# A change to a kernel

A Trainium2 kernel in raw Bass. Each change is traced through the code before it is run; then its result is given, and at the end why.

## The inputs

The reference program's inputs, by name, type and shape:

~~~text
x: float32 [50000, 160]
src: int32 [25000]
dst: int32 [25000]
edge_attr_4: float32 [25000, 4]
edge_attr_64: float32 [25000, 64]
node_vec1: float32 [50000, 1]
L0_gnn_Wm_ss: float32 [64, 64]
L0_gnn_Wm_vv: float32 [32, 64]
L0_gnn_Wm_sv: float32 [64, 32]
L0_gnn_Wm_vs: float32 [32, 32]
L0_gnn_Lm_s: float32 [64, 64]
L0_gnn_Lm_v: float32 [32, 32]
L0_gnn_Wu_ss: float32 [64, 64, 64]
L0_gnn_Wu_vv: float32 [32, 32, 64]
L0_gnn_Wu_sv: float32 [64, 32, 32]
L0_gnn_Wu_vs: float32 [32, 64, 32]
L0_gnn_Lu_s: float32 [64, 64]
L0_gnn_Lu_v: float32 [32, 32]
L1_gnn_lin1_ws: float32 [64, 64]
L1_gnn_lin1_wv: float32 [32, 32]
L1_gnn_fc_w1: float32 [64, 64]
L1_gnn_fc_w2: float32 [64, 224]
L1_gnn_sc_ws: float32 [64, 96]
L1_gnn_sc_wv: float32 [32, 32]
L1_gnn_lin2_ws: float32 [96, 96]
L1_gnn_lin2_wv: float32 [128, 32]
~~~

## The kernel

This version passes the check below. Parts that the changes do not touch are left out, as marked.

~~~python
from contextlib import ExitStack
import concourse.bass as bass
from concourse import mybir
import math
P = 125
NP = 128
F32 = mybir.dt.float32
I32 = mybir.dt.int32
ALU = mybir.AluOpType
ACT = mybir.ActivationFunctionType
AX = mybir.AxisListType
S0, V0, D = 64, 32, 160
VD = 3 * V0
# ... lines 14 to 65 left out
def stage_weights(nc, T, W, sem, NT, DR):
    with ExitStack() as ctx, nc.Block() as block:
        loaded, cleared, scaled, eye_added, sel_made, turned, turn_copied, attr_stored, sums_laid = (sem("w_" + n) for n in (
            "loaded", "cleared", "scaled", "eye", "sel_made", "turned", "turn_copied", "attr_stored", "sums_laid"))
# ... lines 70 to 192 left out
        def _(dve):
# ... lines 194 to 202 left out
            dve.wait_ge(scaled, len(scales) + len(moves))
# ... lines 204 to 209 left out
        def _(act):
# ... lines 211 to 214 left out
            for out, ap, c in moves:
                nc.scalar.mul(out, ap, c).then_inc(scaled, 1)
            act.wait_ge(turned, 1)
            for k, (t, n) in enumerate(blocks):
                at = slice(k % 4 * P, (k % 4 + 1) * P)
                nc.scalar.copy(attr[k // 4][0:4 * n, at], ps_attr[k // 4][0:4 * n, at]).then_inc(turn_copied, 1)
            act.wait_ge(turned, 2)
            nc.scalar.copy(T["sum_x"][:, :, :].rearrange("p k w -> p (k w)"), ps_sum[:, 0:64])
            nc.scalar.copy(T["sum_a"][:, :, :].rearrange("p k w -> p (k w)"), ps_sum[:, 64:192]).then_inc(sums_laid, 1)
            act.wait_ge(sums_laid, 1)
            for ap, c in scales:
                nc.scalar.mul(ap, ap, c).then_inc(scaled, 1)
            act.wait_ge(scaled, len(scales) + len(moves))
def stage_nodes0(nc, T, W, sem, N, NT, DR):
# ... lines 229 to 232 left out
    with ExitStack() as ctx:
# ... lines 234 to 266 left out
        with nc.Block() as block:
# ... lines 268 to 308 left out
            def _(dve):
# ... lines 310 to 321 left out
                def scales(turn, b):
# ... lines 323 to 326 left out
                    nc.vector.scalar_tensor_tensor(shift[b][:, :], mv[b][:, :, 0], -1.0, rstd[b][:, :], ALU.mult,
                                                   ALU.mult).then_inc(shift_done, 1)
# ... lines 329 to 353 left out
                in_turns(dve, NRP, CB, (scales, 2, NCH), (stats, 3, NCH), (compare, 0, NRP), (add, 0, NCH), (repeats, -1, NRP))
                dve.wait_ge(rep_done, NRP)
                target = same[0][:, :, :].rearrange("p k q -> p (k q)")[:, 0:2 * NT]
                toward = hit[0][:, :, :].rearrange("p k q -> p (k q)")[:, 0:2 * NT]
                flat = "p k t -> p (k t)"
                nc.vector.tensor_copy(target, T["idx"][:, :, :].rearrange(flat)).then_inc(target_done, 1)
                dve.wait_ge(target_done, 1)
                nc.vector.tensor_scalar(toward, target, -1.0, T["spare"][:, 0:1], ALU.mult, ALU.add).then_inc(target_done, 1)
                dve.wait_ge(target_done, 2)
                nc.vector.tensor_tensor(toward, toward, rep[:, :, :].rearrange(flat), ALU.mult).then_inc(target_done, 1)
                dve.wait_ge(target_done, 3)
                nc.vector.tensor_tensor(T["put"][:, :, :].rearrange(flat), toward, target, ALU.add).then_inc(target_done, 1)
                dve.wait_ge(target_done, 4)
            @block.gpsimd
            def _(pool):
                def mask(turn, b):
                    c = CB * turn + b
                    pool.wait_ge(compared, c + 1)
                    wait_for(pool, rep_done, c - 2, NRP)
                    nc.gpsimd.tensor_tensor(hit[b % 3][:, :, :], same[b % 3][:, :, :], bcast(T["earlier"][:, :], 1, 2 * TPC),
                                            ALU.mult).then_inc(masked, 1)
                def copy_ends(turn, b):
                    c = CB * turn + b
                    pool.wait_ge(h_done, c + 1)
                    wait_for(pool, hT_made, 2 * (c - 1), 2 * NCH)
                    waits_alone(pool, T)
                    nc.gpsimd.tensor_copy(ends[b % 2][:, :, :], ht[b][:, :, 2 * S0:D]).then_inc(ends_copied, 1)
                in_turns(pool, NRP, CB, (mask, 0, NRP), (copy_ends, 2, NCH))
            @block.scalar
            def _(act):
                def root(turn, b):
                    c = CB * turn + b
                    act.wait_ge(var_done, c + 1)
                    if reused(turn):
                        act.wait_ge(rstd_done, c - CB + 1)
                    nc.scalar.activation(std[b][:, :], mv[b][:, :, 1], ACT.Sqrt, bias=T["eps"][:, 0:1]).then_inc(std_done, 1)
                def relu(turn, b):
                    c = CB * turn + b
                    act.wait_ge(shift_done, c + 1)
                    act.wait_ge(h_stored[b], 16 * turn)
                    for r in range(RPC):
                        ins = nc.scalar.activation(ht[b][:, r, :], xt[b][:, r, :], ACT.Relu,
                                                   bias=shift[b][:, r:r + 1], scale=rstd[b][:, r:r + 1])
                    ins.then_inc(h_done, 1)
                def copy(turn, b, h):
                    c = CB * turn + b
                    act.wait_ge(hT_made, 2 * c + h + 1)
                    wait_for(act, lin_made, 4 * (c - 2) + 2 * h + 2, 4 * NCH)
                    nc.scalar.copy(hT[b % 2][h][:, :], ps_h[h][:, 0:4 * NP])
                    nc.scalar.copy(hT_end[b % 2][h][:, :], ps_e[h][:, 0:NP]).then_inc(hT_copied, 1)
                in_turns(act, NCH, CB, (lambda turn, b: copy(turn, b, 0), 1, NCH), (relu, 2, NCH),
                         (lambda turn, b: copy(turn, b, 1), 1, NCH), (root, 3, NCH))
            @block.tensor
            def _(pe):
                def turn_h(turn, b, h):
                    c = CB * turn + b
                    pe.wait_ge(h_done, c + 1)
                    wait_for(pe, hT_copied, 2 * (c - 1) + h + 1, 2 * NCH)
                    for r in range(4):
                        nc.tensor.transpose(ps_h[h][:, r * NP:(r + 1) * NP], ht[b][:, 4 * h + r, 0:2 * S0],
                                            T["ident"][:, :])
                    pe.wait_ge(ends_copied, c + 1)
                    nc.tensor.transpose(ps_e[h][:, 0:NP], ends[b % 2][:, 4 * h:4 * h + 4, :].rearrange("p r d -> p (r d)"),
                                        T["ident"][:, :]).then_inc(hT_made, 1)
                def linear(turn, b, h):
                    c = CB * turn + b
                    pe.wait_ge(hT_copied, 2 * c + h + 1)
                    for q in (2 * h, 2 * h + 1):
                        wait_for(pe, base_added, 4 * (c - 1) + q + 1, 4 * NCH)
                        for r in range(2):
                            m = (2 * q + r) % 4 * NP
                            nc.tensor.matmul(ps_o[q][0:NP, r * D:(r + 1) * D], hT[b % 2][h][:, m:m + NP],
                                             T["w_lin"][:, :], start=(r == 0), stop=False)
                        ends = slice(q % 2 * 2 * VE, (q % 2 + 1) * 2 * VE)
                        nc.tensor.matmul(ps_o[q][0:NP, 0:2 * D].rearrange("p (r d) -> p r d", r=2)[:, :, S0:D],
                                         hT_end[b % 2][h][ends, :],
                                         T["w_lin_end"][ends, :].rearrange("p (r d) -> p r d", r=2),
                                         start=False, stop=True).then_inc(lin_made, 1)
                in_turns(pe, NCH, CB, (lambda turn, b: turn_h(turn, b, 0), 1, NCH), (lambda turn, b: linear(turn, b, 0), 0, NCH),
                         (lambda turn, b: turn_h(turn, b, 1), 1, NCH), (lambda turn, b: linear(turn, b, 1), 0, NCH))
# ... lines 434 to 440 stand in the diff
    NB = {"D": 4, "P": 4}
    LEAD = {"out": -1, "turn": 1, "msg": 1}
    OUT_AFTER = {2: 0, 4: 1, 7: 2, 9: 3}
    TURN_AFTER = {10: 0, 11: 1, 12: 2, 13: 3}
    MSG_AT, P1_USED_AT, P2_AT, ADD_AT = 1, 2, 3, 4
    VV_AT = {0: (0, 1), 1: (2,), 2: (3, 4), 3: (5,), 4: (6, 7), 5: (8,), 6: (9, 10), 7: (11,)}
    RING = [("out", 0), ("out", 1), ("out", 2), ("out", 3), ("turn", 0), ("turn", 1), ("turn", 2), ("turn", 3), ("msg", 0)]
    def ring_at(c, kind, k):
        if isinstance(c, int):
            s, at = c - LEAD[kind], RING.index((kind, k))
            exists = lambda step, part: 0 <= step + LEAD[part[0]] < NG
            return sum(exists(step, part) for step in range(-2, s) for part in RING) + sum(
                exists(s, part) for part in RING[:at])
        first = 1 + LEAD[kind]
        return c * len(RING) + (ring_at(first, kind, k) - first * len(RING))
    def ring_bank(c, b, kind, k):
        if isinstance(c, int):
            return ring_at(c, kind, k) % 2
        return ring_at(2 + b, kind, k) % 2
    def vector_bank(c, b, rest):
        return (ring_bank(c, b, "msg", 0) + 1 - rest) % 2
    ZW = N * AGW // NP // NT
    ag_v = [DR[n][0:N, :].rearrange("n d -> (n d)").rearrange("(p f) -> p f", p=NP) for n in ("agg", "agg_odd")]
    MOST = 1 << 20
    with ExitStack() as ctx:
        def sb(name, shape, dt=F32):
            return ctx.enter_context(nc.sbuf_tensor(name, shape, dt))
        def pb(name):
            return ctx.enter_context(nc.psum_tensor(name, [128, 512], F32))
        rows = [sb(f"e0_rows{b}", [P, TPG, 2, D]) for b in range(2)]
        vec, twin = sb("e0_vec", [P, TPG, 2, VD]), sb("e0_twin", [P, TPG, 2, S0])
        sT = [sb(f"e0_sT{b}", [2 * S0, GE]) for b in range(2)]
        xT_v, aT_v = sb("e0_xT_v", [VD, GE]), sb("e0_aT_v", [VD, GE])
        hT_s, hT_v = sb("e0_hT_s", [2 * S0, GE]), sb("e0_hT_v", [VD, GE])
        far_v, dir_v, turn_v = sb("e0_far_v", [VD, GE]), sb("e0_dir_v", [VD, GE]), sb("e0_turn_v", [VD, GE])
        dist, dirs = sb("e0_dist", [2 * S0, GE]), sb("e0_dirs", [VD, GE])
        x_s, a_s = sb("e0_x_s", [128, 4, GE]), sb("e0_a_s", [128, 8, GE])
        x_v, a_v = sb("e0_x_v", [128, 3, 2, GE]), sb("e0_a_v", [128, 3, 4, GE])
        duo = {e: [sb(f"e0_duo{e}{k}", [128, 2, GE]) for k in range(NB[e])] for e in "DP"}
        prod = [sb(f"e0_prod{k}", [128, 3, GE]) for k in range(3)]
        sums, uT_v = sb("e0_sums", [128, GE]), sb("e0_uT_v", [VD, GE])
        upd, total = sb("e0_upd", [P, TPG, D]), sb("e0_total", [P, TPG, X1W])
        src_rows, same = sb("e0_src_rows", [NP, TPG, P], I32), sb("e0_same", [P, TPG, P])
        ends = [sb(f"e0_ends{b}", [P, 2, TPG], I32) for b in range(2)]
        put = sb("e0_put", [P, TPG], I32)
        zero = sb("e0_zero", [NP, ZW])
        ps_ring = [pb(f"e0_ps_ring{k}") for k in range(2)]
        ps_y = [pb(f"e0_ps_y{k}") for k in range(4)]
        ps_u, ps_r = pb("e0_ps_u"), pb("e0_ps_r")
        gathered = [sem(f"e0_gathered{b}") for b in range(2)]
        (rows_loaded, attr_loaded, ends_copied, put_copied, vec_copied, ring_made, ring_freed, scaled, p1_made, p1_used,
         p2_made, msg_made, made_d, made_p, duo_summed, y_made, y_used, y_summed, u_copied, r_copied, same_made, added,
         zeroed, agg_cleared, stored, scalar_spread, vector_spread) = (
            sem("e0_" + n) for n in (
                "rows_loaded", "attr_loaded", "ends_copied", "put_copied", "vec_copied", "ring_made", "ring_freed", "scaled",
                "p1_made", "p1_used", "p2_made", "msg_made", "made_d", "made_p", "duo_summed", "y_made", "y_used", "y_summed",
                "u_copied", "r_copied", "same_made", "added", "zeroed", "agg_cleared", "stored",
                "scalar_spread", "vector_spread"))
        made = {"D": made_d, "P": made_p}
        def pipeline(eng, step):
            def steps(turn, b):
                def group(lead):
                    c = 2 * turn + b + lead
                    if isinstance(c, int) and not 0 <= c < NG:
                        return None
                    return c, (b + lead) % 2
                step(group(-1), group(0), group(1), group(2))
            for s in range(-2, 4):
                steps(s // 2, s % 2)
            with eng.Fori(2, NG // 2 - 1) as turn:
                steps(turn, 0)
                steps(turn, 1)
            for s in range(NG - 2, NG + 1):
                steps(s // 2, s % 2)
        def duo_buffer(eng, c, q):
            e = BOTH[q]
            n = OF[e].index(q)
            same_buffer = [k for k in range(len(OF[e])) if k % NB[e] == n % NB[e]]
            if n >= NB[e]:
                wait_for(eng, duo_summed, c * len(BOTH) + OF[e][n - NB[e]] + 1, MOST)
# ... lines 521 to 523 left out
        with nc.Block() as block:
            @block.sync
            def _(sp):
                def attributes(c, b):
                    wait_for(sp, p1_used, c, NG)
                    at = bass.ds(c * GE, GE)
                    for i in range(3):
                        sp.dma_start(dirs[i * V0:(i + 1) * V0, :],
                                     DR["ea_t"][i, at].partition_broadcast(V0)).then_inc(attr_loaded, 16)
                    sp.dma_start(dist[:, :], DR["ea_t"][3, at].partition_broadcast(2 * S0)).then_inc(attr_loaded, 16)
                def rows_of(c, b):
                    wait_for(sp, same_made, c, NG)
                    sp.dma_start(src_rows[:, :, :].rearrange("p t q -> p (t q)"),
                                 W["src_rows"][bass.ds(c * GE, GE)].partition_broadcast(NP)).then_inc(rows_loaded, 16)
# ... lines 538 to 541 left out
                def store_x(c, b):
                    sp.wait_ge(ring_freed, ring_at(c, "turn", 1) + 1)
# ... lines 544 to 548 left out
                    sp.dma_start(DR["x_s"][b], sT[b][0:S0, :]).then_inc(stored, 16)
                    sp.dma_start(DR["x_v"][b], xT_v[:, :]).then_inc(stored, 16)
# ... lines 551 to 559 left out
                def store_a_s(c, b):
                    sp.wait_ge(ring_freed, ring_at(c, "msg", 0) + 1)
                    waits_alone(sp, T)
                    sp.dma_start(DR["a_s"][b], sT[b][S0:2 * S0, :]).then_inc(stored, 16)
# ... lines 564 to 614 left out
            def _(pool):
                def indices(c, b):
                    wait_for(pool, ring_made, ring_at(c - 2, "turn", 3) + 1 if not isinstance(c, int) or c >= 2 else 0, MOST)
                    wait_for(pool, vec_copied, c - 1, NG)
                    waits_alone(pool, T)
                    nc.gpsimd.tensor_copy(ends[b][:, :, :], T["idx"][:, :, bass.ds(c * TPG, TPG)]).then_inc(ends_copied, 1)
                    pool.wait_ge(ends_copied, c + 1)
                    waits_alone(pool, T)
                def gather(c, b, j):
                    pool.indirect_dma_start(rows[b][:, j, 0, :], None, DR["h0"],
                                            bass.IndirectOffsetOnAxis(ends[b][:, 0, j:j + 1], 0)).then_inc(gathered[b], 16)
                    pool.indirect_dma_start(rows[b][:, j, 1, :], None, DR["h0"],
                                            bass.IndirectOffsetOnAxis(ends[b][:, 1, j:j + 1], 0)).then_inc(gathered[b], 16)
                def pairs_scalar(c, b, q):
                    if OF["P"][0] == q:
                        pool.wait_ge(scalar_spread, 192 * (c + 1))
                    out = duo_buffer(pool, c, q)
                    k, m = q // 4, q % 4
                    nc.gpsimd.tensor_tensor(out[:, :, :], bcast(x_s[:, k, :], 1, 2), a_s[:, 2 * m:2 * m + 2, :],
                                            ALU.mult).then_inc(made_p, 1)
                def pairs_vector(c, b, q):
                    if OF["P"][NS["P"]] == len(SS) + q:
                        pool.wait_ge(vector_spread, 288 * (c + 1))
                    out = duo_buffer(pool, c, len(SS) + q)
                    i, k, m = q // 4, q % 4 // 2, q % 2
                    nc.gpsimd.tensor_tensor(out[:, :, :], bcast(x_v[:, i, k, :], 1, 2), a_v[:, i, 2 * m:2 * m + 2, :],
                                            ALU.mult).then_inc(made_p, 1)
                def targets(c, b):
                    wait_for(pool, added, 16 * TPG * c, MOST)
                    waits_alone(pool, T)
                    nc.gpsimd.tensor_copy(put[:, :], T["put"][:, 0, bass.ds(c * TPG, TPG)]).then_inc(put_copied, 1)
                    pool.wait_ge(put_copied, c + 1)
                def scatter(c, b, j):
                    pool.wait_ge(ring_freed, ring_at(c, "out", 2 + j // 2) + 1)
                    wait_for(pool, added, 16 * (TPG * c + j), MOST)
                    waits_alone(pool, T)
                    pool.indirect_dma_start(DR["x1"], bass.IndirectOffsetOnAxis(put[:, j:j + 1], 0),
                                            total[:, j, :], None, compute_op=ALU.add).then_inc(added, 16)
                def step(o, c, n, n2):
                    if n2:
                        indices(*n2)
                        for j in range(TPG):
                            gather(*n2, j)
                    if o:
                        targets(*o)
                        scatter(*o, 0)
                    j = 0
                    for q in range(len(VV)):
                        if VV[q] == "P":
                            if c:
                                pairs_vector(*c, q)
                            j += 1
                            if o and j in (2, 4, 6):
                                scatter(*o, j // 2)
                    for q in range(len(SS)):
                        if n and SS[q] == "P":
                            pairs_scalar(*n, q)
                nc.gpsimd.memset(total[:, :, :], 0.0).then_inc(zeroed, 1)
                pool.wait_ge(zeroed, 2)
                pipeline(pool, step)
                pool.wait_ge(added, 16 * NT)
            @block.vector
            def _(dve):
                def compare(c, b):
                    dve.wait_ge(rows_loaded, 16 * (c + 1))
                    mine = T["idx"][:, 0, bass.ds(c * TPG, TPG)]
                    nc.vector.tensor_tensor(same[:, :, :], src_rows[0:P, :, :], bcast(mine, 2, P),
                                            ALU.is_equal).then_inc(same_made, 1)
                def pairs_scalar(c, b, q):
                    if OF["D"][0] == q:
                        dve.wait_ge(scalar_spread, 192 * (c + 1))
                    out = duo_buffer(dve, c, q)
                    k, m = q // 4, q % 4
                    nc.vector.tensor_tensor(out[:, :, :], bcast(x_s[:, k, :], 1, 2), a_s[:, 2 * m:2 * m + 2, :],
                                            ALU.mult).then_inc(made_d, 1)
                def pairs_vector(c, b, q):
                    if OF["D"][NS["D"]] == len(SS) + q:
                        dve.wait_ge(vector_spread, 288 * (c + 1))
                    out = duo_buffer(dve, c, len(SS) + q)
                    i, k, m = q // 4, q % 4 // 2, q % 2
# ... lines 695 to 706 stand in the diff
                def add_message(c, b):
                    dve.wait_ge(p2_made, c + 1)
                    nc.vector.tensor_tensor(aT_v[:, :], ps_ring[vector_bank(c, b, 1)][0:VD, 0:GE], turn_v[:, :], ALU.add).then_inc(msg_made, 1)
                def weigh(c, b, y):
                    dve.wait_ge(y_made, 16 * c + y + 1)
                    wait_for(dve, y_summed, 16 * c + max(0, y - 2), MOST)
                    a, w = y // 2, ps_y[y % 4][:, 0:GE]
                    by = a_v[:, :, a // 2, :] if y % 2 == 0 else x_v[:, :, a // 4, :]
                    nc.vector.tensor_tensor(prod[y % 3][:, :, :], bcast(w, 1, 3), by, ALU.mult).then_inc(y_used, 1)
                def step(o, c, n, n2):
                    if o:
                        compare(*o)
                    if c:
                        for q in range(len(SS)):
                            if SS[q] == "D":
                                pairs_scalar(*c, q)
                    if n:
                        scale(*n)
                    for a in range(8):
                        for q in VV_AT.get(a, ()):
                            if c and VV[q] == "D":
                                pairs_vector(*c, q)
                        if n and a == P1_USED_AT:
                            turn_message(*n)
                        if n and a == ADD_AT:
                            add_message(*n)
                        if c:
                            weigh(*c, 2 * a)
                            weigh(*c, 2 * a + 1)
                nc.vector.memset(zero[:, :], 0.0).then_inc(zeroed, 1)
                pipeline(dve, step)
            @block.scalar
            def _(act):
                def made_in(c, b, kind, k):
                    act.wait_ge(ring_made, ring_at(c, kind, k) + 1)
                    return ps_ring[ring_bank(c, b, kind, k)]
                def order_vec(c, b):
                    act.wait_ge(gathered[b], 64 * (c + 2 - b))
                    nc.scalar.copy(twin[:, :, :, :], bcast(rows[b][:, :, 1, 0:S0], 2, 2))
                    nc.scalar.copy(vec[:, :, :, :].rearrange("p t k (i u) -> p (t k) i u", i=3),
                                   rows[b][:, :, :, S0:D].rearrange("p t k (u i) -> p (t k) i u", i=3)).then_inc(vec_copied, 1)
                def copy_turned(c, b, k):
# ... lines 749 to 756 stand in the diff
                def copy_sums(c, b):
                    act.wait_ge(duo_summed, (c + 1) * len(BOTH))
                    nc.scalar.copy(sums[:, :], ps_u[:, 0:GE]).then_inc(u_copied, 1)
                def copy_vector_sums(c, b):
                    act.wait_ge(y_summed, 16 * (c + 1))
                    nc.scalar.copy(uT_v[:, :], ps_r[0:VD, 0:GE]).then_inc(r_copied, 1)
                def copy_out(c, b, k):
                    x = made_in(c, b, "out", k)
                    h = slice(k % 2 * 2, k % 2 * 2 + 2)
                    if k >= 2:
                        wait_for(act, added, 16 * (TPG * (c - 1) + 2 * (k - 1)), MOST)
                    out = upd[:, h, :] if k < 2 else total[:, h, 0:D]
                    nc.scalar.copy(out, x[0:P, 0:2 * D].rearrange("p (t d) -> p t d", t=2)).then_inc(ring_freed, 1)
                def step(o, c, n, n2):
                    if o:
                        copy_vector_sums(*o)
                    for q in range(len(SS)):
                        if q in OUT_AFTER and o:
                            copy_out(*o, OUT_AFTER[q])
                        if q == 8 and n:
                            order_vec(*n)
                        if q in TURN_AFTER and n:
                            copy_turned(*n, TURN_AFTER[q])
                    if n:
                        copy_message(*n)
                    if c:
                        copy_sums(*c)
                act.wait_ge(zeroed, 2)
                pipeline(act, step)
            @block.tensor
            def _(pe):
                eye = T["ident"][0:P, 0:P]
                def free_in(c, b, kind, k):
                    wait_for(pe, ring_freed, ring_at(c, kind, k) - 1, MOST)
                    return ps_ring[ring_bank(c, b, kind, k)]
                def sum_duo(c, b, q):
                    e = BOTH[q]
                    if q == 0:
                        wait_for(pe, u_copied, c, NG)
                    pe.wait_ge(made[e], c * len(OF[e]) + OF[e].index(q) + 1)
                    x = duo[e][OF[e].index(q) % NB[e]]
                    if q < len(SS):
                        first = 2 * q
                    else:
                        v = q - len(SS)
                        first = 32 + 4 * (v % 4 // 2) + 2 * (v % 2)
                    for n in range(2):
                        half = slice(n * S0, (n + 1) * S0)
                        ins = nc.tensor.matmul(ps_u[half, 0:GE], T["w_pair"][:, first + n, :], x[:, n, :],
                                               start=(q == 0), stop=(q == len(BOTH) - 1))
                    ins.then_inc(duo_summed, 1)
                def turn(c, b, k):
                    if k == 0:
                        pe.wait_ge(vec_copied, c + 1)
                    if k < 2:
                        wait_for(pe, (p1_used, msg_made)[k], c, NG)
                    x = free_in(c, b, "turn", k)
                    waits_alone(pe, T)
                    for j in range(TPG):
                        if k % 2:
                            ins = nc.tensor.transpose(x[0:VD, j * P:(j + 1) * P], vec[:, j, k // 2, :], eye)
                        elif k:
                            ins = nc.tensor.transpose(x[0:2 * S0, j * P:(j + 1) * P],
                                                      twin[:, j, :, :].rearrange("p k u -> p (k u)"), eye)
                        else:
                            ins = nc.tensor.transpose(x[0:S0, j * P:(j + 1) * P], rows[b][:, j, 0, 0:S0], eye)
                    ins.then_inc(ring_made, 1)
                def message(c, b):
                    pe.wait_ge(scaled, c + 1)
                    x = free_in(c, b, "msg", 0)
                    waits_alone(pe, T)
                    ws, wv = T["w_msg_s"], T["w_msg_v"]
                    nc.tensor.matmul(x[S0:2 * S0, 0:GE], ws[:, 0:S0], hT_s[:, :], start=True, stop=False)
                    nc.tensor.matmul(x[S0:2 * S0, 0:GE], wv[:, 0:S0], dir_v[:, :], start=False, stop=True).then_inc(ring_made, 1)
                    pe.wait_ge(ring_freed, ring_at(c, "msg", 0))
                    nc.tensor.matmul(ps_ring[vector_bank(c, b, 0)][0:VD, 0:GE], ws[0:S0, S0:S0 + VD], hT_s[0:S0, :], start=True,
                                     stop=True).then_inc(p1_made, 1)
                def message_rest(c, b):
                    pe.wait_ge(p1_used, c + 1)
                    pe.wait_ge(ring_freed, ring_at(c, "msg", 0) + 1)
                    x, wv = ps_ring[vector_bank(c, b, 1)], T["w_msg_v"]
                    nc.tensor.matmul(x[0:VD, 0:GE], wv[:, S0:S0 + VD], far_v[:, :], start=True, stop=False)
                    nc.tensor.matmul(x[0:VD, 0:GE], wv[:, S0 + VD:S0 + 2 * VD], hT_v[:, :], start=False,
                                     stop=True).then_inc(p2_made, 1)
                def vector_weights(c, b, a):
                    wait_for(pe, y_used, 16 * c + 2 * a - 2, MOST)
                    for y, part in ((2 * a, slice(0, S0)), (2 * a + 1, slice(S0, 2 * S0))):
                        nc.tensor.matmul(ps_y[y % 4][:, 0:GE], T["w_vec"][part, a, :], sT[b][part, :], start=True,
                                         stop=True).then_inc(y_made, 1)
                def sum_vector(c, b, y):
# ... lines 847 to 851 left out
                    for i in range(3):
                        ins = nc.tensor.matmul(ps_r[32 * i:32 * i + 32, 0:GE], w, prod[y % 3][:, i, :], start=(y == 0),
                                               stop=(y == 15))
                    ins.then_inc(y_summed, 1)
                def out_rows(c, b, k):
# ... lines 857 to 866 left out
                    ins.then_inc(ring_made, 1)
                def sum_tiles(c, b, k):
                    if k == 2:
                        pe.wait_ge(same_made, c + 1)
                    pe.wait_ge(ring_freed, ring_at(c, "out", k - 2) + 1)
# ... lines 872 to 875 left out
                    ins.then_inc(ring_made, 1)
                def step(o, c, n, n2):
                    for q in range(len(SS)):
# ... lines 879 to 889 left out
                    for a in range(8):
                        if c and a < 7:
                            vector_weights(*c, a + 1)
                        for q in VV_AT.get(a, ()):
                            if c:
                                sum_duo(*c, len(SS) + q)
# ... lines 896 to 906 left out
def stage_edges1(nc, T, W, sem, NT, DR):
    NGR = NT // TPG
    es_v = W["edge_attr_64"].rearrange("(p t) c -> p (t c)", p=P)
    with ExitStack() as ctx:
# ... lines 911 to 929 left out
        hT_s = sb("e1_hT_s", [2 * S0, 2 * P])
        hT_v = sb("e1_hT_v", [VD, TPG * P])
# ... lines 932 to 964 left out
        with nc.Block() as block:
# ... lines 966 to 1009 left out
            def _(dve):
# ... lines 1011 to 1021 left out
                def scales(turn, b):
# ... lines 1023 to 1026 left out
                    nc.vector.scalar_tensor_tensor(shift[b][:, :], mv[b][:, :, 0], -1.0, rstd[b][:, :], ALU.mult,
                                                   ALU.mult).then_inc(shift_done, 1)
                def attributes(turn, b):
# ... lines 1030 to 1032 left out
                    nc.vector.tensor_tensor(ea[b][:, :, 0:4], att, a.broadcast_to([P, TPG, 4]), ALU.mult)
                    nc.vector.tensor_tensor(ea[b][:, :, 4:6], att[:, :, 1:3], a.broadcast_to([P, TPG, 2]),
                                            ALU.mult).then_inc(ea_done, 1)
# ... lines 1036 to 1043 left out
                def silu(turn, b):
# ... lines 1045 to 1047 left out
                    nc.vector.tensor_tensor(hid[:, :], ps_hid[:, 0:2 * P], sig[:, :], ALU.mult).then_inc(silu_done, 1)
                def messages(turn, b):
# ... lines 1050 to 1059 left out
                    tt(ws[:, :, :, :], f[:, :, 0:128].rearrange("p t (k c) -> p t k c", k=2),
                       bcast(hs[b][:, :, :], 2, 2), ALU.mult).then_inc(mid_step, 1)
                    tt(w3e[:, :, :], f[:, :, 128:160], e0.broadcast_to([P, TPG, V0]), ALU.mult).then_inc(mid_step, 1)
                    tt(dots[:, :, :, :], v[:, :, 0:3, :], bcast(e1, 3, V0), ALU.mult).then_inc(mid_step, 1)
                    tt(cr1[:, :, :, :], v[:, :, 1:4, :], bcast(ea[b][:, :, 3:6], 3, V0), ALU.mult).then_inc(mid_step, 1)
                    tt(cr2[:, :, :, :], v[:, :, 2:5, :], bcast(ea[b][:, :, 2:5], 3, V0), ALU.mult).then_inc(mid_step, 1)
                    dve.wait_ge(mid_step, MID * g + 1)
                    tt(mid_s[:, :, 0:64], ws[:, :, 0, :], e0.broadcast_to([P, TPG, 64]), ALU.mult).then_inc(mid_step, 1)
                    tt(mid_v[:, :, :, 0:64], bcast(ws[:, :, 1, :], 2, 3), bcast(e1, 3, 64), ALU.mult).then_inc(mid_step, 1)
                    dve.wait_ge(mid_step, MID * g + 5)
                    tt(mid_v[:, :, :, 64:96], v[:, :, 0:3, :], bcast(w3e[:, :, :], 2, 3), ALU.mult).then_inc(mid_step, 1)
# ... lines 1071 to 1075 left out
                    tt(mid_v[:, :, :, 96:128], cr1[:, :, :, :], bcast(f[:, :, 192:224], 2, 3), ALU.mult).then_inc(mid_step, 1)
                    tt(mid_s[:, :, 64:96], dot[:, :, :], f[:, :, 160:192], ALU.mult).then_inc(mid_done, 1)
                in_turns(dve, NGR, GB, (scales, 3, NGR), (attributes, 3, NGR), (stats, 4, NGR), (compare, 1, NGR), (messages, 0, NGR), (silu, 2, NGR))
            @block.scalar
            def _(act):
# ... lines 1081 to 1103 left out
                def copy_es(turn, b):
# ... lines 1105 to 1107 left out
                    nc.scalar.copy(esT[:, :], ps_esT[:, 0:2 * P]).then_inc(es_copied, 1)
# ... lines 1109 to 1113 left out
                def copy_h1(turn, b):
# ... lines 1115 to 1117 left out
                    nc.scalar.copy(hT_s[:, :], ps_hT_s[:, 0:2 * P])
                    nc.scalar.copy(hT_v[:, :], ps_hT_v[0:VD, 0:TPG * P]).then_inc(h1_copied, 1)
                def copy_products(turn, b):
# ... lines 1121 to 1124 left out
                    for k in range(2):
                        ins = nc.scalar.copy(fc[b][:, k:TPG:2, :],
# ... lines 1127 to 1129 left out
                    for k in range(2):
                        o = ps_lin[k][0:P, 0:2 * D].rearrange("p (t c) -> p t c", t=2)
                        t2 = slice(k, TPG, 2)
                        nc.scalar.copy(hs[b][:, t2, :], o[:, :, 0:S0])
                        nc.scalar.copy(hv[b][:, t2, 0:3, :], o[:, :, S0:D].rearrange("p t (i c) -> p t i c", i=3))
                        ins = nc.scalar.copy(hv[b][:, t2, 3:5, :],
                                             o[:, :, S0:S0 + 64].rearrange("p t (i c) -> p t i c", i=2))
                    ins.then_inc(lin_copied, 1)
                def copy_sums(turn, b):
# ... lines 1139 to 1141 left out
                    nc.scalar.copy(mT_s[:, :], ps_mid_s[0:96, 0:TPG * P])
                    for i in range(3):
                        ins = nc.scalar.copy(mT_v[:, i, :], ps_mid_v[i][:, 0:TPG * P])
                    ins.then_inc(sums_copied, 1)
                def copy_total(turn, b):
# ... lines 1147 to 1151 left out
                    for k in range(2):
                        ins = nc.scalar.copy(total[b][:, 2 * k:2 * k + 2, :],
# ... lines 1154 to 1158 left out
            def _(pe):
# ... lines 1160 to 1191 left out
                def products(turn, b):
# ... lines 1193 to 1202 left out
                    for j in range(TPG):
                        half, cols = half_of(j)
                        o, at = ps_lin[j % 2], j // 2 * D
                        nc.tensor.matmul(o[0:P, at:at + S0], hT_s[half, cols], T["w_in_s"][half, :], start=True, stop=True)
                    for j in range(TPG):
                        o, at = ps_lin[j % 2], j // 2 * D
                        ins = nc.tensor.matmul(o[0:P, at + S0:at + D], hT_v[:, j * P:(j + 1) * P], T["w_in_v"][:, :],
# ... lines 1210 to 1240 left out
def stage_nodes1(nc, T, W, sem, N, DR, out):
# ... lines 1242 to 1244 left out
    with ExitStack() as ctx:
# ... lines 1246 to 1272 left out
        with nc.Block() as block:
# ... lines 1274 to 1297 left out
            def _(dve):
# ... lines 1299 to 1309 left out
                def scales(turn, b):
# ... lines 1311 to 1314 left out
                    for r in range(DVE_ROWS, RPC):
                        ins = nc.vector.tensor_scalar(shift[b][:, r:r + 1], mv[b][:, r, 0:1], rstd[b][:, r:r + 1], -1.0,
                                                      ALU.mult, ALU.mult)
                    ins.then_inc(shift_done, 1)
                def normalise(turn, b):
# ... lines 1320 to 1322 left out
                    for r in range(DVE_ROWS):
                        ins = nc.vector.tensor_scalar(ht[b][:, r, :], xt[b][:, r, 0:D], mv[b][:, r, 0:1],
                                                      rstd[b][:, r:r + 1], ALU.subtract, ALU.mult)
# ... lines 1326 to 1335 left out
                def apply_gate(turn, b):
                    c = CB * turn + b
                    dve.wait_ge(gate_done, c + 1)
                    nc.vector.tensor_tensor(ht[b][:, :, 0:64], pre[b][:, :, 0:64], gate[:, :, 0:64], ALU.mult)
                    nc.vector.tensor_tensor(ht[b][:, :, 64:160].rearrange("p r (w i) -> p r w i", i=3),
                                            pre[b][:, :, 96:192].rearrange("p r (i w) -> p r w i", i=3),
                                            bcast(gate[:, :, 64:96], 3, 3), ALU.mult).then_inc(gated, 1)
# ... lines 1343 to 1345 left out
            def _(pool):
                def scale(turn, b):
                    c = CB * turn + b
                    pool.wait_ge(pre_added, 4 * (c + 1))
                    nc.gpsimd.tensor_tensor(pre[b][:, :, :], pre[b][:, :, :],
                                            xt[b][:, :, D:D + 1].broadcast_to([NP, RPC, AGW]), ALU.mult).then_inc(pre_scaled, 1)
# ... lines 1352 to 1365 left out
            def _(act):
# ... lines 1367 to 1380 left out
                def copy(turn, b, h):
                    c = CB * turn + b
                    act.wait_ge(hT_made, 2 * c + h + 1)
                    wait_for(act, sc_made, 4 * (c - 2) + 2 * h + 2, 4 * NCH)
                    nc.scalar.activation(hT[b % 2][h][:, :], ps_h[h][:, 0:4 * NP], ACT.Relu)
                    nc.scalar.activation(hT_end[b % 2][h][:, :], ps_e[h][:, 0:NP], ACT.Relu).then_inc(hT_copied, 1)
# ... lines 1387 to 1391 left out
                in_turns(act, NCH, CB, (lambda turn, b: copy(turn, b, 0), 1, NCH), (sigmoid, -1, NCH),
                         (lambda turn, b: copy(turn, b, 1), 1, NCH), (relu, 2, NCH), (root, 3, NCH))
# ... lines 1394 to 1482 left out
~~~

## The check

Each version is built for the chip and then run in the instruction-level simulator with its race detector on. The run must end, and the outputs must be finite and agree with the reference within bounds. A version can fail by a data race, a semaphore race, a deadlock, NaN or inf, wrong values, a read of memory that it has not written, or a refusal by the build. The simulator fills memory that was never written with NaN and refuses most reads of bytes that still belong to an earlier tile.

## Change 1, to the kernel above

~~~diff
--- before.py
+++ after.py
@@ -434,7 +434,7 @@
 def stage_edges0(nc, T, W, sem, N, NT, DR):
     NG = NT // TPG
     GE = TPG * P
-    SS, VV = "PPPPDDDDDDDDDDDD", "PDPPDPPDPPDP"
+    SS, VV = "PPPPDDDDDDDDDDDD", "PPDPPDPPDPPD"
     BOTH = SS + VV
     OF = {e: [q for q, x in enumerate(BOTH) if x == e] for e in "DP"}
     NS = {e: SS.count(e) for e in "DP"}
@@ -695,12 +695,13 @@
                     nc.vector.tensor_tensor(out[:, :, :], bcast(x_v[:, i, k, :], 1, 2), a_v[:, i, 2 * m:2 * m + 2, :],
                                             ALU.mult).then_inc(made_d, 1)
                 def scale(c, b):
-                    dve.wait_ge(ring_freed, ring_at(c, "turn", 3) + 1)
+                    turned_s, turned_v = (ps_ring[ring_bank(c, b, "turn", k)] for k in (2, 3))
                     dve.wait_ge(attr_loaded, 64 * (c + 1))
-                    far_s = hT_s[S0:2 * S0, :]
-                    nc.vector.tensor_tensor(far_s, far_s, dist[S0:2 * S0, :], ALU.mult)
-                    nc.vector.tensor_tensor(far_v[:, :], hT_v[:, :], dist[0:VD, :], ALU.mult)
-                    nc.vector.tensor_tensor(dir_v[:, :], hT_v[:, :], dirs[:, :], ALU.mult).then_inc(scaled, 1)
+                    dve.wait_ge(ring_made, ring_at(c, "turn", 2) + 1)
+                    nc.vector.tensor_tensor(hT_s[S0:2 * S0, :], turned_s[S0:2 * S0, 0:GE], dist[S0:2 * S0, :], ALU.mult)
+                    dve.wait_ge(ring_made, ring_at(c, "turn", 3) + 1)
+                    nc.vector.tensor_tensor(far_v[:, :], turned_v[0:VD, 0:GE], dist[0:VD, :], ALU.mult)
+                    nc.vector.tensor_tensor(dir_v[:, :], turned_v[0:VD, 0:GE], dirs[:, :], ALU.mult).then_inc(scaled, 1)
                 def turn_message(c, b):
                     dve.wait_ge(p1_made, c + 1)
                     nc.vector.tensor_tensor(turn_v[:, :], ps_ring[vector_bank(c, b, 0)][0:VD, 0:GE], dirs[:, :], ALU.mult).then_inc(p1_used, 1)
@@ -749,8 +750,8 @@
                     x = made_in(c, b, "turn", k)
                     if k == 0:
                         wait_for(act, y_made, 16 * (c - 1), MOST)
-                    out = (sT[b][0:S0, :], xT_v[:, :], hT_s[:, :], hT_v[:, :])[k]
-                    nc.scalar.copy(out, x[0:(S0, VD, 2 * S0, VD)[k], 0:GE]).then_inc(ring_freed, 1)
+                    out = (sT[b][0:S0, :], xT_v[:, :], hT_s[0:S0, :], hT_v[:, :])[k]
+                    nc.scalar.copy(out, x[0:(VD if k % 2 else S0), 0:GE]).then_inc(ring_freed, 1)
                 def copy_message(c, b):
                     x = made_in(c, b, "msg", 0)
                     nc.scalar.copy(sT[b][S0:2 * S0, :], x[S0:2 * S0, 0:GE]).then_inc(ring_freed, 1)
~~~

### Trace

1. Inventory.
 - Hunk 1: `VV` changes from "PDPPDPPDPPDP" to "PPDPPDPPDPPD". This feeds `OF`, `duo` buffer indices, `made_d`/`made_p`/`duo_summed` thresholds, and the places of Pool scatters.
 - Hunk 2, `scale` on VectorE: the wait on `ring_freed` for turn 3 goes and two waits on `ring_made` come. The inputs move from SBUF `hT_s`/`hT_v` to `ps_ring` banks. It writes `hT_s[64:128]`, `far_v`, `dir_v`.
 - Hunk 3, `copy_turned` on ScalarE: k=2 now copies only rows 0:64 into `hT_s[0:64]`. k=3 still copies rows 0:96 into `hT_v`, and k=0 and 1 keep their ranges.

2. Counts for hunk 1. The old P places are 0,2,3,5,6,8,9,11 and the D places 1,4,7,10. The new P places are 0,1,3,4,6,7,9,10 and the D places 2,5,8,11. Both split 8 to 4, so `len(OF["P"])` is 12 and `len(OF["D"])` is 16, as before. The first vector P is `OF["P"][4]` = 16 and the first vector D is `OF["D"][12]` = 18, so both `vector_spread` waits still fire on each engine's first vector pair. Operands and weights depend on q alone (`i, k, m` and `first`), so each product meets its own weights.

3. Could the new order deadlock through the duo buffers?
 - D indices 12 to 15 wait for the sums of D indices 8 to 11, which are q=12..15. With c=0 the thresholds are 13, 14, 15, 16, all inside the scalar part.
 - P index 8 (q=22) waits for q=16, threshold 17. Index 9 (q=23) waits for 18, index 10 (q=25) for q=19, threshold 20, and index 11 (q=26) for 21. Each is an earlier sum.
 - VectorE makes q=18, 21, 24, 27 at a=1, 3, 5, 7, ahead of that a's `weigh`. TensorE sums them in the same a, after `vector_weights(a + 1)`, whose wait is for 16c+2a `y_used`, met by the previous a.
 - At a=7, `a < 7` removes the weights call, and q=27 is made before `weigh(14)`. No cycle appears there. The `sum_vector` calls stand in left-out lines and their places are not touched.

4. Pool scatters. `j` reaches 2, 4, 6 at q=1, 4, 7 instead of 2, 5, 8. They wait for `ring_freed` of "out" 2 or 3, which ScalarE gives from its own sequence. TensorE's scalar sums for c use P products made one step earlier, so the earlier scatters close no loop. The lines that refill `x_v` and `a_v` are left out; totals per group are unchanged.

5. Does TensorE still see complete `hT_s`? `scaled` no longer covers ScalarE's copy of turn 2. In the first group, `ring_at(0, "turn", 0)` is 0, because no "out" exists at that step. Turn 2 is 2, turn 3 is 3, msg is 4. `message` waits `scaled >= 1`, then `free_in` waits `ring_freed >= 3`, which is the completion of the turn 2 copy. Rows 0:64 are written before the matmul. Rows 64:128 come from VectorE before `scaled`. Both halves of `hT_s` have a writer.

6. `hT_v` is read by `message_rest`, which waits `ring_freed >= ring_at(msg) + 1` = 5, beyond the turn 3 copy. The p1 matmul writes rows 0:96 of the bank opposite msg. It waits `ring_freed >= 4`, so ScalarE has left turn 3's bank, and `scaled` says VectorE has left it too.

7. Can TensorE overwrite a ring bank under VectorE's new reads? Turn 2 at index 2 is in bank 0, turn 3 at index 3 in bank 1, msg at 4 in bank 0. Both later writes follow `pe.wait_ge(scaled, c + 1)` on the same queue. `scaled` rides on the last of the three VectorE operations in a strict FIFO. In a middle group the period is 9 entries, so the parity alternates, but turn 3 and msg still stand in opposite banks. `ring_bank(c, b, ...)` with `2 + b` has the parity of c, since c - (2+b) is even and 9 times an even number is even. The bank choice is right in the loop and in the tail.

8. Overwrites of the outputs: ScalarE and VectorE both wait for this group's `ring_made` before writing `hT_s`. TensorE completes matmuls in program order, so the earlier group's message has read `hT_s` and `dir_v`. For `far_v` the same holds if `message_rest` precedes the next turns; the exact placement is in left-out lines and did not change.

9. Legality: each new `tensor_tensor` has one PSUM input and one SBUF input. Starts are 64/64/64 for `hT_s` and 0/0/0 for the others. The dtype is F32. Nothing is refused here.

10. Turn 2's bank has two concurrent readers: ScalarE on partitions 0:64 and VectorE on 64:128. These are quadrants 0 and 1 against 2 and 3. The Trainium skill's PSUM page lets different quadrants of one bank be accessed together, so this pair closes.

11. Turn 3's bank: ScalarE waits in `made_in` for `ring_made >= ring_at(c, "turn", 3) + 1` and reads `x[0:96, 0:GE]`. VectorE waits for exactly the same value and reads `turned_v[0:VD, 0:GE]` twice. Is there another edge between them? The removed line `dve.wait_ge(ring_freed, ring_at(c, "turn", 3) + 1)` was the edge. ScalarE has no wait for `scaled` before its copy. In group 0 both wait for `ring_made >= 4`, then read bank 1, quadrants 0 to 2. The pair is unordered in every group.

12. These are reads only, so no byte can change between them. However, the Trainium skill's PSUM page (bank collisions) states that ScalarE-read with VectorE-read on one bank and quadrant raises `PSUM_COLLISION` and mostly returns wrong data, reads against reads included. The pair in step 11 is that case. ScalarE waits for turn 3 only after its turn 2 copy and VectorE only after its first product, so the starts lie near each other.

13. Weighing. The duo reorder, thresholds, bank parity and TensorE handovers hold. The one fault is the shared, unordered access of turn 3's bank by ScalarE and VectorE, present from the first group. The forecast is a PSUM bank conflict reported as a race. The doubt is whether the detector counts two reads; if it does not, the printed data dependences would let the version through.

Verdict before the run: it fails with a data race (chance of passing: 36 in 100).

### Result

The version failed with a data race.

~~~text
PsumBankConflict: PSUM bank conflict (core 0): Activation READ(e0_ps_ring1) and the earlier DVE READ(e0_ps_ring1) both use PSUM bank 1, partitions 0-31, and nothing orders them: the earlier instruction is DVE instruction #1299 and engine Activation is only synchronized with DVE instructions through #1296.
Prior Instruction I-4693 : DVE TensorTensor out=[dt.float32@e0_dir_v_set:[[500, 96], [1, 500]]] in=[dt.float32@e0_ps_ring1_set:[[512, 96], [1, 500]], dt.float32@e0_dirs_set:[[500, 96], [1, 500]]] op=AluOpType.mult  update:S[e0_scaled]++1
Current Instruction I-5633 : ACT TensorCopy wait:S[e0_ring_made]>=4 out=[dt.float32@e0_hT_v_set:[[500, 96], [1, 500]]] in=[dt.float32@e0_ps_ring1_set:[[512, 96], [1, 500]]]  update:S[e0_ring_freed]++1
~~~

## Trying a fix

Step 11 found this: DVE #1299 is the `dir_v` product, and the `hT_v` copy, known only through #1296, is unordered against it. `scaled` must precede that copy. Hidden besides: hunk 1 moves VectorE's first `vector_spread` wait behind `weigh` 0 and 1, which read `a_v` and `x_v`.

~~~diff
--- before.py
+++ after.py
@@ -710,4 +710,6 @@
                     nc.vector.tensor_tensor(aT_v[:, :], ps_ring[vector_bank(c, b, 1)][0:VD, 0:GE], turn_v[:, :], ALU.add).then_inc(msg_made, 1)
                 def weigh(c, b, y):
+                    if y == 0:
+                        dve.wait_ge(vector_spread, 288 * (c + 1))
                     dve.wait_ge(y_made, 16 * c + y + 1)
                     wait_for(dve, y_summed, 16 * c + max(0, y - 2), MOST)
@@ -751,4 +753,6 @@
                     if k == 0:
                         wait_for(act, y_made, 16 * (c - 1), MOST)
+                    if k == 3:
+                        act.wait_ge(scaled, c + 1)
                     out = (sT[b][0:S0, :], xT_v[:, :], hT_s[0:S0, :], hT_v[:, :])[k]
                     nc.scalar.copy(out, x[0:(VD if k % 2 else S0), 0:GE]).then_inc(ring_freed, 1)
~~~

`scaled` follows both VectorE reads, so ScalarE enters turn 3's bank afterwards. VectorE needs only `ring_made` for turn 3, which needs turn 1 freed, so that wait closes no printed cycle. The `vector_spread` wait at `weigh` 0 restores the order that q=1 at a=0 gave. Left-out guards on the refill of `x_v` and `a_v`, and the two-quadrant sharing of turn 2's bank, remain the doubts; passing is likely. Chance of passing: 88 in 100.

The patched version passed the check.

The pass bears out ordering turn 3's two readers (simulator only, not run on a chip). The patch cures the conflict; it gives up overlapping the `hT_v` copy with the products in `scale`. No run tested the `vector_spread` hunk alone, so that fault is likely, not shown; the refill lines are left out. "needs only `ring_made`" is false: `scale` also waits for `attr_loaded`, and `compare` and the scalar pairs precede it. "`scaled` must precede that copy" is too strong: the rule would be met as well if VectorE's two reads of turn 3 waited for the copy.

## Why change 1 failed

The deciding rule is in the message and in the Trainium skill's PSUM page: accesses of two engines to one bank and quadrant must be ordered, two reads included. A chip would be harmed too if the two reads overlap. Before the change VectorE's `scale` waited for ScalarE's copy of turn 3, and its products read only SBUF, so `scale` read no ring bank.

The trace in hindsight. The forecast before the run was right, and steps 11 and 12 decided it. The result settles step 13's doubt: the detector counts two reads. Step 12's closing inference is not established: `attr_loaded` and VectorE's earlier work can delay `scale`, so the two reads need not start near each other.

The patched version bears out step 10. It leaves turn 2's two readers unordered, in separate quadrants, and passes. It also keeps the new `VV` order, so it ran without a deadlock once the reads were ordered.

Step 2 stopped too early. The `vector_spread` wait does fire on VectorE's first vector pair, but that pair moved from a=0 to a=1, and `weigh` 0 and 1 read `x_v` and `a_v` at a=0 without it. Step 13's statement that the reorder holds is therefore in doubt.

Steps 3, 4 and 8 leaned partly on left-out lines. Step 8 need not have: `turn` with k=1 waits for `msg_made`, which follows `p2_made`, so printed lines close the reuse of `far_v`.

To carry over. When an engine's access moves to a PSUM bank that another engine also uses, check that the two accesses are ordered, directly or through a third engine, on each shared bank and quadrant, reads included; a common wait on the producer does not order two readers. When a reorder moves a wait, check also which later reads relied on its old place.
